# A change to a kernel

A Trainium2 kernel in Tile for eight cores. Each change is traced through the code before it is run; then its result is given, and at the end why.

## The inputs

From the reference program:

~~~python
kernel_name = 'mk_xattn_seq_d2_seqx_r8_a01c1d'
~~~

The reference program's inputs, by name, type and shape, before any split over the cores:

~~~text
x: bfloat16 [2, 512, 128]
ctx_768: bfloat16 [2, 154, 96]
L0_xattn_Wq: bfloat16 [128, 128]
L0_xattn_bq: bfloat16 [128]
L0_xattn_Wk: bfloat16 [96, 128]
L0_xattn_bk: bfloat16 [128]
L0_xattn_Wv: bfloat16 [96, 128]
L0_xattn_bv: bfloat16 [128]
L0_xattn_Wo: bfloat16 [128, 128]
L0_xattn_bo: bfloat16 [128]
L0_xattn_ln_g: bfloat16 [128]
L0_xattn_ln_b: bfloat16 [128]
L0_xattn_W1: bfloat16 [128, 512]
L0_xattn_b1: bfloat16 [512]
L0_xattn_W2: bfloat16 [512, 128]
L0_xattn_b2: bfloat16 [128]
L1_xattn_Wq1: bfloat16 [128, 1024]
L1_xattn_Wk1: bfloat16 [128, 1024]
L1_xattn_Wv1: bfloat16 [128, 1024]
L1_xattn_Wo1: bfloat16 [1024, 128]
L1_xattn_bo1: bfloat16 [128]
L1_xattn_Wq2: bfloat16 [128, 1024]
L1_xattn_Wk2: bfloat16 [96, 1024]
L1_xattn_Wv2: bfloat16 [96, 1024]
L1_xattn_Wo2: bfloat16 [1024, 128]
L1_xattn_bo2: bfloat16 [128]
L1_xattn_Wp: bfloat16 [128, 1024]
L1_xattn_bp: bfloat16 [1024]
L1_xattn_Wf: bfloat16 [512, 128]
L1_xattn_bf: bfloat16 [128]
L1_xattn_g1: bfloat16 [128]
L1_xattn_b1: bfloat16 [128]
L1_xattn_g2: bfloat16 [128]
L1_xattn_b2: bfloat16 [128]
L1_xattn_g3: bfloat16 [128]
L1_xattn_b3: bfloat16 [128]
~~~

## The kernel

This version passes the check below. Parts that the changes do not touch are left out, as marked.

~~~python
import numpy as np
# ... lines 2 to 8 stand in the diff
F32 = mybir.dt.float32
# ... lines 10 to 19 stand in the diff
    bd = (p[:, None] // 32 == p[None, :] // 32).astype(np.float32)
    h = np.arange(16)
    live = (p[:, None] % 32 < 26)
    m0 = ((p[:, None] // 32 == h[None, :] // 4) & live).astype(np.float32)
    m2 = ((p[:, None] // 32 == h[None, :] % 4) & live).astype(np.float32)
    mj = ((p[:, None] // 8) % 4 == np.arange(4)[None, :]).astype(np.float32)
    hm = (p[:, None] // 8 == h[None, :]).astype(np.float32)
    return np.concatenate([bd, m0, m2, mj, hm], axis=1).astype(ml_dtypes.bfloat16)
# ... lines 28 to 32 left out
def kernel(tc, ins, outs):
    nc = tc.nc
    out = outs[0]
    L0 = lambda n: ins["L0_xattn_" + n]
    L1 = lambda n: ins["L1_xattn_" + n]
    groups = [list(range(8))]
    ppid = nc.tensor.partition_id()
    slot0 = nc.tensor.snap((ppid // 4) * 4)
    ctab = nc.inline_tensor(_consts(), name="ctab")
    itab = nc.inline_tensor(_ind4(), name="itab")
    with (
        tc.sbuf_pool(name="w", bufs=1) as wp,
        tc.sbuf_pool(name="a", bufs=1) as ap,
        tc.sbuf_pool(name="d", bufs=2) as dp,
        tc.sbuf_pool(name="e", bufs=5) as ep,
        tc.sbuf_pool(name="f", bufs=1) as fp,
        tc.psum_pool(name="pm", bufs=2) as pm,
# ... lines 50 to 63 stand in the diff
        col = {(n, f is L0): i for i, (n, f) in enumerate(vlist)}
        vc = wp.tile([P, len(vlist)], BF, name="vc")
        rows = wp.tile([1, 5, P], BF, name="rows")
        rlist = [("bo", L0), ("b2", L0), ("bo1", L1), ("bo2", L1), ("bf", L1)]
# ... lines 68 to 86 stand in the diff
        ind4 = wt("ind4", [4, 512], itab[:, :], gp)
# ... lines 88 to 106 stand in the diff
        vload("b3", L1, sp)
        wpp = wt("wpp", [P, 1024], L1("Wp")[:, :], sp)
        bpr = wt("bpr", [4, 2, P], L1("bp").rearrange("(a c f) -> c a f", a=2, c=4), sp)
        wf = wt("wf", [P, 4, P], L1("Wf").rearrange("(c p) f -> p c f", p=P), sp)
        rload("bf", L1, sp)
        bd = cst[:, 0:P]
        m0 = cst[:, 128:144]
        m2 = cst[:, 144:160]
        mj = cst[:, 160:164]
        hm = cst[:, 164:180]
        ones = wp.tile([1, P], BF, name="ones")
        onesc = wp.tile([P, 1], BF, name="onesc")
        nc.vector.memset(onesc[:], 1.0)
# ... lines 120 to 148 stand in the diff
        tcx = misc([96, 2, 80], BF, nm="tcx")
        for i in range(2):
            nc.tensor.transpose(tcx[:, i, 0:77], cx[:, i, :], ident[0:77, 0:77])
        nc.vector.tensor_copy(ctxT[:, 0:154].rearrange("p (a b) -> p a b", a=2), tcx[:, :, 0:77])
# ... lines 153 to 177 stand in the diff
        qbf = qb[:].rearrange("p a b -> p (a b)")
        el = ap.tile([P, 512], BF, name="el")
        e0 = ap.tile([P, 4, 512], BF, name="e0")
        sl = po.tile([P, 512], F32, tag="o", name="sl")
        nc.tensor.matmul(sl[:], lhsT=k0[:, 1, :], rhs=qbf, start=True, stop=True)
        nc.scalar.activation(el[:], sl[:], AF.Exp, scale=sc0)
        for gq in range(2):
            s = pss.tile([P, 2, 512], F32, tag="s", name="s")
            for u in range(2):
# ... lines 187 to 199 stand in the diff
            mm = nc.tensor.matmul(o0[:, j::4, :], lhsT=el[:, j * P:(j + 1) * P], rhs=v0l[:, j::4, :],
                                  start=(j == 0), stop=False, skip_group_check=True)
            if j == 0:
                first = mm
            else:
                after(mm, first)
        for h in range(16):
            g, j = h // 4, h % 4
            nc.tensor.matmul(o0[:, h, :], lhsT=e0[:, g, j * P:(j + 1) * P], rhs=v0m[:, h, :],
                             start=False, stop=(h == 15), skip_group_check=True)
        rall = ap.tile([P, 48, 1], F32, name="rall")
        r0 = rall[:, 0:16]
        nc.vector.reciprocal(r0, o0[:, :, 8:9])
        a0 = ap.tile([P, P], BF, name="a0")
        nc.vector.tensor_tensor(a0[:].rearrange("p (h d) -> p h d", h=16), o0[:, :, 0:8],
                                r0.broadcast_to([P, 16, 8]), op=OP.mult)
        ta = misc([P, P], BF, nm="ta")
        nc.tensor.transpose(ta[:], a0[:], ident)
        aT = ap.tile([P, P], BF, name="aT")
        nc.vector.tensor_scalar(aT[:], ta[:], scalar1=c_("bv", True), scalar2=None, op0=OP.add)
# ... lines 220 to 225 stand in the diff
            nc.vector.bn_stats(st[:], src)
            nc.vector.bn_aggr(mv[:], st[:])
            lv = dp.tile([P, 1], F32, name="lv", tag="lv")
            rs = dp.tile([P, 1], F32, name="rs", tag="rs")
            ln = nc.scalar.activation(lv[:], mv[:, 1:2], AF.Ln, bias=eps[:])
            ex = nc.scalar.activation(rs[:], lv[:], AF.Exp, scale=-0.5)
# ... lines 232 to 237 stand in the diff
            nc.tensor.transpose(tp[:], hn[:], ident)
            hT = ap.tile([P, P], BF, name="hT" + tag)
            nc.vector.tensor_scalar(hT[:], tp[:], scalar1=c_(gname, l0), scalar2=c_(bname, l0),
                                    op0=OP.mult, op1=OP.add)
            return hT
        hT = layernorm_T(ops[:], "ln_g", "ln_b", True, "0", True)
        xo = ap.tile([P, P], F32, name="xo")
        nc.vector.tensor_tensor(xo[:], ops[:], x0[:], op=OP.add)
        hps = po.tile([P, 4, P], F32, tag="o", name="hps")
        nc.tensor.matmul(hps[:].rearrange("p a b -> p (a b)"), lhsT=b1r[:], rhs=ind4[:], start=True, stop=False)
        for c in range(4):
            nc.tensor.matmul(hps[:, c, :], lhsT=w1[:, c * P:(c + 1) * P], rhs=hT[:], start=False, stop=(c == 3))
        hg = ap.tile([P, 4, P], BF, name="hg")
        gl = nc.scalar.activation(hg[:], hps[:], AF.Gelu)
        after(gl, tables["last"])
        tables["last"] = nc.scalar.preload_act_table_set(EXPSET)
# ... lines 254 to 349 stand in the diff
        def scores(g, cp):
            s = pss.tile([P, 2, 512], F32, tag="s", name="s")
            for u in range(2):
# ... lines 353 to 369 stand in the diff
                c = 2 * cp + v
                for i in range(4):
                    mm = nc.tensor.matmul(og[:, i, :], lhsT=es[u][:, v, i * P:(i + 1) * P], rhs=vx[:, c, 4 * g + i, :],
                                          start=(c == 0 and i == 0), stop=(c == 3 and i == 3), skip_group_check=True)
                    if c == 0 and i == 0:
# ... lines 375 to 440 stand in the diff
        with tc.collective(replica_groups=groups, shared_outs=[okall[:]], sems=1) as cc:
# ... lines 442 to 448 stand in the diff
            nc.tensor.matmul(t[:].rearrange("p a b -> p (a b)"), lhsT=bpr[:, base // 4, :], rhs=ind4[:], start=True, stop=False)
            for c in range(4):
                k = base + c
# ... lines 452 to 466 stand in the diff
        nc.tensor.matmul(okps[:], lhsT=onesc[:], rhs=okb[:], start=True, stop=True)
        oki = ap.tile([1, 8], mybir.dt.int32, name="oki")
        okm = ap.tile([1, 1], mybir.dt.int32, name="okm")
# ... lines 470 to 481 stand in the diff
            def ft(shape, name, dt=BF):
                return fp.tile(shape, dt, tag=name, name=name)
            def transposed(src, name, rows_=P, cols=P):
                t = misc([cols, rows_], BF, nm="ftp")
                nc.tensor.transpose(t[:], src, ident)
                o = ft([cols, rows_], name)
                nc.vector.tensor_copy(o[:], t[:])
                return o
            def mm_sb(lhsT, rhs, m, n, name):
                t = misc([m, n], nm="fmm")
                nc.tensor.matmul(t[:], lhsT=lhsT, rhs=rhs, start=True, stop=True)
                o = ft([m, n], name)
                nc.vector.tensor_copy(o[:], t[:])
                return o
            def attend(qT, kT, scale, dst, vals, d):
                n = kT.shape[-1]
                s = misc([P, n], nm="fs")
                nc.tensor.matmul(s[:], lhsT=qT, rhs=kT, start=True, stop=True)
                mx = ft([P, 1], "fmx", F32)
                nm = ft([P, 1], "fnm", F32)
                sm = ft([P, 1], "fsm", F32)
                rc = ft([P, 1], "frc", F32)
                nc.vector.tensor_reduce(mx[:], s[:], axis=X, op=OP.max)
                nc.vector.tensor_scalar(nm[:], mx[:], scalar1=-scale, scalar2=None, op0=OP.mult)
                p = ft([P, n], "fp%d" % n)
                nc.scalar.activation(p[:], s[:], AF.Exp, bias=nm[:], scale=scale, accum_out=sm[:])
                nc.vector.reciprocal(rc[:], sm[:])
                parts = [transposed(p[:, a:min(a + P, n)], "fpT%d" % (a + n), cols=min(P, n - a)) for a in range(0, n, P)]
                o = po.tile([P, d], F32, tag="o", name="fo")
                for i, (pt, v) in enumerate(zip(parts, vals)):
                    nc.tensor.matmul(o[:], lhsT=pt[:], rhs=v, start=(i == 0), stop=(i == len(vals) - 1))
                nc.vector.tensor_scalar(dst, o[:], scalar1=rc[:], scalar2=None, op0=OP.mult)
# ... lines 514 to 526 left out
            with tc.For_i(0, 8, 1) as i:
                xs = ft([P, P], "fxs")
                nc.vector.tensor_copy(xs[:], xg[:, ds(i, 1), :].rearrange("p a f -> p (a f)"))
                cT = ft([96, 160], "fcT")
# ... lines 531 to 534 left out
                qT = ft([P, P], "fqT")
                nc.vector.tensor_scalar(qT[:], t[:], scalar1=c_("bq", True), scalar2=None, op0=OP.add)
                kT = mm_sb(wk0[:], cT[:, 0:154], P, 154, "fkT")
# ... lines 538 to 540 left out
                with tc.For_i(0, 16, 1) as h:
                    qm = ft([P, P], "fqm")
                    nc.vector.tensor_tensor(qm[:], qT[:], hm[:, ds(h, 1)].broadcast_to([P, P]), op=OP.mult)
                    oh = ft([P, 8], "foh")
                    vh = ft([P, 8], "fvh")
                    vl = ft([26, 8], "fvl")
                    nc.vector.tensor_copy(vh[:], vM[:, ds(h * 8, 8)])
                    nc.vector.tensor_copy(vl[:], vL[:, ds(h * 8, 8)])
                    attend(qm[:], kT[:], float(8 ** -0.5), oh[:], [vh[:], vl[:]], 8)
                    nc.vector.tensor_copy(an[:, ds(h * 8, 8)], oh[:])
                t = misc([P, P], BF, nm="fta")
                nc.tensor.transpose(t[:], an[:], ident)
                aT_ = ft([P, P], "faT")
                nc.vector.tensor_scalar(aT_[:], t[:], scalar1=c_("bv", True), scalar2=None, op0=OP.add)
                ops_ = po.tile([P, P], F32, tag="o", name="fops")
                rowbias(ops_[:], "bo", True, False)
                nc.tensor.matmul(ops_[:], lhsT=aT_[:], rhs=wo0[:], start=False, stop=True)
                l0o = ft([P, P], "fl0o", F32)
                nc.vector.tensor_copy(l0o[:], ops_[:])
                hT_ = layernorm_T(l0o[:], "ln_g", "ln_b", True, "f", True)
                hp = pss.tile([P, 4, P], F32, tag="s", name="fhp")
# ... lines 562 to 564 left out
                hg_ = ft([P, 4, P], "fhg")
                nc.scalar.activation(hg_[:], hp[:], AF.Gelu)
                f_ = po.tile([P, P], F32, tag="o", name="ff")
                rowbias(f_[:], "b2", True, False)
                for c in range(4):
                    nc.tensor.matmul(f_[:], lhsT=hg_[:, c, :], rhs=w2[:, c, :], start=False, stop=(c == 3))
                nc.vector.tensor_tensor(l0o[:], l0o[:], xs[:], op=OP.add)
                xr = ft([P, P], "fxr", F32)
                nc.vector.tensor_tensor(xr[:], f_[:], l0o[:], op=OP.add)
                nc.vector.tensor_copy(x1g[:, ds(i, 1), :].rearrange("p a f -> p (a f)"), xr[:])
                xn_ = layernorm_T(xr[:], "g1", "b1", False, "f", False)
                nc.vector.tensor_copy(xng[:, ds(i, 1), :].rearrange("p a f -> p (a f)"), xn_[:])
# ... lines 577 to 584 stand in the diff
                    xq = ft([P, P], "fxq")
                    nc.vector.tensor_copy(xq[:], xb[:, ds(j, 1), :].rearrange("p a f -> p (a f)"))
# ... lines 587 to 617 stand in the diff
                    for base in (4, 0):
                        t = pss.tile([P, 4, P], F32, tag="s", name="fhp")
                        nc.tensor.matmul(t[:].rearrange("p a b -> p (a b)"), lhsT=bpr[:, base // 4, :], rhs=ind4[:], start=True, stop=False)
                        for c in range(4):
                            k = base + c
                            nc.tensor.matmul(t[:, c, :], lhsT=wpp[:, k * P:(k + 1) * P], rhs=xq[:], start=False, stop=(c == 3))
                        hh.append(t)
                    gg_ = ft([P, 4, P], "fhg")
                    nc.scalar.activation(gg_[:], hh[0][:], AF.Gelu)
                    ag_ = ft([P, 4, P], "fag")
                    nc.vector.tensor_tensor(ag_[:], hh[1][:], gg_[:], op=OP.mult)
                    y = po.tile([P, P], F32, tag="o", name="fy3")
                    rowbias(y[:], "bf", True, False)
                    for c in range(4):
                        nc.tensor.matmul(y[:], lhsT=ag_[:, c, :], rhs=wf[:, c, :], start=False, stop=(c == 3))
                    xo_ = ft([P, P], "fxo")
                    nc.vector.tensor_tensor(xo_[:], y[:], xb3[:], op=OP.add)
                    nc.vector.tensor_copy(fout[:, ds(b0 + j, 1), :].rearrange("p a f -> p (a f)"), xo_[:])
# ... lines 636 to 638 left out
~~~

## The check

Each version is built for the chip and then run in the instruction-level simulator with its race detector on. The run must end, and the outputs must be finite and agree with the reference within bounds. A version can fail by a data race, a semaphore race, a deadlock, NaN or inf, wrong values, a read of memory that it has not written, or a refusal by the build. The simulator fills memory that was never written with NaN and refuses most reads of bytes that still belong to an earlier tile. Tile gives a tile its slot at its first write; tiles of one tag take their slots in the order in which the code first writes them, while other ready work may be reordered; a deadlock over slots is found when the kernel is built. The race detector takes semaphore waits and drains, with what follows from them, as order. Queue order serves between TensorE's matmuls and transposes, except in the row-tile case below; on another engine it does not order a compute instruction's write after an earlier compute instruction's read, whatever the distance. It also counts as data races, when nothing orders them, two engines on one PSUM bank and 32-partition quadrant, reads included; two matmuls from different row tiles of one tiling mode into one bank and quadrant; and two Pool instructions in which different Q7 cores both read or both write the same 16 partitions, the cores being counted from each operand's start partition. A wait on an engine's compute instruction covers its earlier compute instructions. Most reads of SBUF or PSUM bytes last written under another tensor's name are refused, padding included.

## Change 1, to the kernel above

~~~diff
--- before.py
+++ after.py
@@ -2,7 +2,6 @@
 import ml_dtypes
 from concourse import mybir
 import concourse.bass as bass
-from concourse.masks import make_identity
 AF = mybir.ActivationFunctionType
 OP = mybir.AluOpType
 BF = mybir.dt.bfloat16
@@ -10,10 +9,16 @@
 P = 128
 SAFE_LO, SAFE_HI = 1e-30, 1e30
 EXPSET = "natural_log_exp_and_others"
+GELUSET = "gelu_and_others"
 def input_shard_spec():
     return {
         "x": ("core_a", ("core_b", "hbm"), None),
         "ctx_768": ("core_a", None, None),
+        "L1_xattn_Wq1": (None, ("core_a", "core_b", "hbm")),
+        "L1_xattn_Wk1": (None, ("core_a", "core_b", "hbm")),
+        "L1_xattn_Wq2": (None, ("core_b", "hbm")),
+        "L1_xattn_Wk2": (None, ("core_b", "hbm")),
+        "L1_xattn_Wv2": (None, ("core_b", "hbm")),
     }
 def _consts():
     p = np.arange(P)
@@ -50,14 +55,21 @@
         tc.psum_pool(name="po", bufs=2) as po,
         tc.psum_pool(name="pss", bufs=2) as pss,
     ):
+        def after(inst, first):
+            tc.add_manual_dep(inst.ins, first.ins.name,
+                              mybir.DependencyInfo(mybir.DependencyClass.NoSync, mybir.DependencyReason.DATA),
+                              reason="order")
         def wt(name, shape, src, eng):
             t = wp.tile(shape, BF, name=name)
-            eng.dma_start(out=t[:], in_=src)
+            last[0] = eng.dma_start(out=t[:], in_=src)
             return t
+        last = [None]
         def row(src, n=1):
             return src[:].rearrange("(a f) -> a f", a=n)
         ident_t = wp.tile([P, P], BF, name="ident")
-        make_identity(nc, ident_t[:])
+        nc.vector.memset(ident_t[:], 0.0)
+        idi = nc.gpsimd.affine_select(out=ident_t[:], in_=ident_t[:], compare_op=OP.not_equal, fill=1.0, base=0,
+                                      pattern=[[-1, P]], channel_multiplier=1)
         ident = ident_t[:]
         vlist = [("bq", L0), ("bv", L0), ("ln_g", L0), ("ln_b", L0),
                  ("g1", L1), ("b1", L1), ("g2", L1), ("b2", L1), ("g3", L1), ("b3", L1)]
@@ -68,19 +80,22 @@
         roff = {n: i for i, (n, f) in enumerate(rlist)}
         def vload(n, f, eng):
             i = col[(n, f is L0)]
-            eng.dma_start(out=vc[:, i:i + 1], in_=f(n)[:].rearrange("(p a) -> p a", a=1))
+            last[0] = eng.dma_start(out=vc[:, i:i + 1], in_=f(n)[:].rearrange("(p a) -> p a", a=1))
         def rload(n, f, eng):
-            eng.dma_start(out=rows[:, roff[n], :], in_=row(f(n)))
+            last[0] = eng.dma_start(out=rows[:, roff[n], :], in_=row(f(n)))
         sp, act, gp = nc.sync, nc.scalar, nc.gpsimd
         cx = wt("cx", [77, 2, 96], ins["ctx_768"][0].rearrange("(p two) f -> p two f", two=2), sp)
         x0 = wt("x0", [P, P], ins["x"][0], act)
         wk0 = wt("wk0", [96, P], L0("Wk")[:, :], sp)
-        cst = wt("cst", [P, 180], ctab[:, :], act)
-        wq0 = wt("wq0", [P, P], L0("Wq")[:, :], sp)
-        vload("bq", L0, act)
+        wq0 = wt("wq0", [P, P], L0("Wq")[:, :], act)
+        cst = wt("cst", [P, 180], ctab[:, :], sp)
+        tables = {"last": nc.scalar.preload_act_table_set(EXPSET)}
+        after(tables["last"], last[0])
+        vload("bq", L0, gp)
+        after(last[0], idi)
+        wv0 = wt("wv0", [96, P], L0("Wv")[:, :], sp)
         vload("bv", L0, gp)
         rload("bo", L0, gp)
-        wv0 = wt("wv0", [96, P], L0("Wv")[:, :], sp)
         vload("ln_g", L0, gp)
         vload("ln_b", L0, gp)
         b1r = wt("b1r", [4, P], row(L0("b1"), 4), gp)
@@ -88,19 +103,19 @@
         rload("b2", L0, gp)
         vload("g1", L1, gp)
         vload("b1", L1, gp)
+        wq1 = wt("wq1", [P, P], L1("Wq1")[:, :], sp)
+        wk1 = wt("wk1", [P, P], L1("Wk1")[:, :], sp)
+        wk2 = wt("wk2", [96, 256], L1("Wk2")[:, :], sp)
+        wq2 = wt("wq2", [P, 256], L1("Wq2")[:, :], sp)
+        wv2 = wt("wv2", [96, 256], L1("Wv2")[:, :], sp)
         wo0 = wt("wo0", [P, P], L0("Wo")[:, :], sp)
-        wk1 = wt("wk1", [P, 1024], L1("Wk1")[:, :], sp)
         w1 = wt("w1", [P, 512], L0("W1")[:, :], sp)
         w2 = wt("w2", [P, 4, P], L0("W2").rearrange("(c p) f -> p c f", p=P), sp)
-        wk2 = wt("wk2", [96, 1024], L1("Wk2")[:, :], sp)
-        wv2 = wt("wv2", [96, 1024], L1("Wv2")[:, :], sp)
-        wq1 = wt("wq1", [P, 1024], L1("Wq1")[:, :], sp)
         wv1 = wt("wv1", [P, 1024], L1("Wv1")[:, :], sp)
         wo1 = wt("wo1", [P, 8, P], L1("Wo1").rearrange("(c p) f -> p c f", p=P), sp)
         rload("bo1", L1, sp)
         vload("g2", L1, sp)
         vload("b2", L1, sp)
-        wq2 = wt("wq2", [P, 1024], L1("Wq2")[:, :], sp)
         wo2 = wt("wo2", [P, 8, P], L1("Wo2").rearrange("(c p) f -> p c f", p=P), sp)
         rload("bo2", L1, sp)
         vload("g3", L1, sp)
@@ -120,29 +135,22 @@
         nc.vector.memset(ones[:], 1.0)
         eps = wp.tile([P, 1], F32, name="eps")
         nc.vector.memset(eps[:], 1e-5)
-        tables = {"last": nc.scalar.preload_act_table_set(EXPSET)}
         v0m = ap.tile([P, 16, 9], BF, name="v0m")
         v0l = ap.tile([P, 16, 9], BF, name="v0l")
-        v2m = ap.tile([P, 16, 65], BF, name="v2m")
-        v2l = ap.tile([P, 16, 65], BF, name="v2l")
         vx = ap.tile([P, 4, 16, 65], BF, name="vx")
-        k2l = ap.tile([P, 8, 64], BF, name="k2l")
         ctxT = ap.tile([96, 160], BF, name="ctxT")
+        KM, KL, VM, VL, XW = 0, 512, 640, 900, 1160
+        xco = ap.tile([P, XW], BF, name="xco")
+        vmo = xco[:, VM:VL].rearrange("p (h d) -> p h d", d=65)
+        vlo = xco[:, VL:XW].rearrange("p (h d) -> p h d", d=65)
         nc.vector.memset(ctxT[:, 154:160], 0.0)
         nc.vector.memset(v0m[:, :, 8:9], 1.0)
-        nc.vector.memset(v2m[:, :, 64:65], 1.0)
+        nc.vector.memset(vmo[:, :, 64:65], 1.0)
         nc.vector.memset(vx[:, :, :, 64:65], 1.0)
-        nc.vector.memset(k2l[:], 0.0)
-        nc.vector.tensor_copy(v0l[:, :, 8:9], m0.unsqueeze(2))
-        nc.vector.tensor_copy(v2l[:, :, 64:65], m2.unsqueeze(2))
         def misc(shape, dt=F32, nm="m"):
             return pm.tile(shape, dt, tag="m", name=nm)
-        def after(inst, first):
-            tc.add_manual_dep(inst.ins, first.ins.name,
-                              mybir.DependencyInfo(mybir.DependencyClass.NoSync, mybir.DependencyReason.DATA),
-                              reason="accumulation group start")
         def rowbias(ps, n, start, stop):
-            nc.tensor.matmul(ps, lhsT=ones[:, :], rhs=rows[:, roff[n], :], start=start, stop=stop)
+            nc.tensor.matmul(ps, lhsT=ones[:, 0:ps.shape[0]], rhs=rows[:, roff[n], :], start=start, stop=stop)
         def c_(n, l0=False):
             i = col[(n, l0)]
             return vc[:, i:i + 1]
@@ -153,25 +161,25 @@
         tx = misc([P, P], BF, nm="tx")
         nc.tensor.transpose(tx[:], x0[:], ident)
         xT = ap.tile([P, P], BF, name="xT")
-        nc.scalar.copy(xT[:], tx[:])
+        nc.vector.tensor_copy(xT[:], tx[:])
         ctxl4 = ap.tile([96, 4, 32], BF, name="ctxl4")
-        nc.vector.tensor_copy(ctxl4[:], ctxT[:, 128:160].unsqueeze(1).broadcast_to([96, 4, 32]))
         ctxL = ctxl4[:].rearrange("p a b -> p (a b)")
         kps = misc([P, 2, P], nm="kps")
         nc.tensor.matmul(kps[:, 0, :], lhsT=wk0[:], rhs=ctxT[:, 0:128], start=True, stop=True)
-        nc.tensor.matmul(kps[:, 1, :], lhsT=wk0[:], rhs=ctxL, start=True, stop=True)
+        nc.tensor.matmul(kps[:, 1, :], lhsT=wk0[:], rhs=ctxT[:, 128:160].unsqueeze(1).broadcast_to([96, 4, 32]),
+                         start=True, stop=True)
         qps = misc([P, P], nm="qps")
         nc.tensor.matmul(qps[:], lhsT=wq0[:], rhs=xT[:], start=True, stop=True)
         k0 = ap.tile([P, 2, P], BF, name="k0")
+        bqm = ap.tile([P, 2], F32, name="bqm")
+        nc.vector.tensor_tensor(bqm[:], mj[:, 2:4], c_("bq", True).broadcast_to([P, 2]), op=OP.mult)
+        mjf = ap.tile([P, 2], F32, name="mjf")
+        nc.vector.tensor_copy(mjf[:], mj[:, 2:4])
         nc.vector.tensor_tensor(k0[:, 1, :], kps[:, 1, :], bd, op=OP.mult)
         nc.scalar.copy(k0[:, 0, :], kps[:, 0, :])
-        bqm = ap.tile([P, 2], F32, name="bqm")
-        nc.vector.tensor_tensor(bqm[:], mj[:, 2:4], c_("bq", True).broadcast_to([P, 2]), op=OP.mult)
         qb = ap.tile([P, 4, P], BF, name="qb")
         nc.vector.scalar_tensor_tensor(qb[:, 0:2], in0=qps[:].unsqueeze(1).broadcast_to([P, 2, P]), scalar=c_("bq", True),
                                        in1=mj[:, 0:2].unsqueeze(2).broadcast_to([P, 2, P]), op0=OP.add, op1=OP.mult)
-        mjf = ap.tile([P, 2], F32, name="mjf")
-        nc.vector.tensor_copy(mjf[:], mj[:, 2:4])
         for j in range(2):
             nc.scalar.activation(qb[:, 2 + j, :], qps[:], AF.Identity, bias=bqm[:, j:j + 1], scale=mjf[:, j:j + 1])
         sc0 = float(8 ** -0.5)
@@ -187,13 +195,55 @@
                 g = gq * 2 + u
                 nc.tensor.matmul(s[:, u, :], lhsT=k0[32 * g:32 * g + 32, 0, :], rhs=qb[32 * g:32 * g + 32, :, :],
                                  start=True, stop=True, tile_position=(32 * g, 0))
-            nc.scalar.activation(e0[:, 2 * gq:2 * gq + 2, :], s[:], AF.Exp, scale=sc0)
+            tables["last"] = nc.scalar.activation(e0[:, 2 * gq:2 * gq + 2, :], s[:], AF.Exp, scale=sc0)
+        nc.vector.tensor_copy(ctxl4[:], ctxT[:, 128:160].unsqueeze(1).broadcast_to([96, 4, 32]))
+        nc.vector.tensor_copy(v0l[:, :, 8:9], m0.unsqueeze(2))
+        nc.vector.tensor_copy(vlo[:, :, 64:65], m2[:, 0:4].unsqueeze(2))
         vps = misc([P, 2, P], nm="vps")
         nc.tensor.matmul(vps[:, 0, :], lhsT=ctxT[:, 0:128], rhs=wv0[:], start=True, stop=True)
         nc.tensor.matmul(vps[:, 1, :], lhsT=ctxL, rhs=wv0[:], start=True, stop=True)
         nc.vector.tensor_copy(v0m[:, :, 0:8], vps[:, 0, :].rearrange("p (h d) -> p h d", h=16))
         nc.vector.tensor_tensor(v0l[:, :, 0:8], vps[:, 1, :].rearrange("p (h d) -> p h d", h=16),
                                 m0.unsqueeze(2).broadcast_to([P, 16, 8]), op=OP.mult)
+        wT = ap.tile([P, 4, P], BF, name="wT")
+        t = misc([P, 4, P], BF, nm="wTp")
+        for i, w in enumerate((wq1[:], wk1[:], wq2[:, 0:P], wq2[:, P:2 * P])):
+            nc.tensor.transpose(t[:, i, :], w, ident)
+            if i == 1:
+                nc.vector.tensor_copy(wT[:, 0:2, :], t[:, 0:2, :])
+        nc.vector.tensor_copy(wT[:, 2:4, :], t[:, 2:4, :])
+        t = misc([P, 2, P], nm="mps")
+        for u in range(2):
+            nc.tensor.matmul(t[:, u, :], lhsT=wT[64 * u:64 * u + 64, 0, :], rhs=wT[64 * u:64 * u + 64, 1, :],
+                             start=True, stop=True, tile_position=(64 * u, 0))
+        mo = ap.tile([P, 2 * P], BF, name="mo")
+        nc.vector.tensor_copy(mo[:], t[:].rearrange("p a b -> p (a b)"))
+        mall = ap.tile([P, 8, 2 * P], BF, name="mall")
+        with tc.collective(replica_groups=groups, shared_outs=[mall[:]], sems=1) as cc:
+            (recv,) = cc.sems
+            cc.remote_dma_broadcast_einops(mall[:], mo[:], remote_sem=recv, repeat="R p f -> S p R f")
+            cc.wait_inc(recv, 16, acquire=[mall[:]])
+        k2 = ap.tile([P, 2, 160], BF, name="k2")
+        t = misc([P, 2, 160], nm="k2ps")
+        for i in range(2):
+            nc.tensor.matmul(t[:, i, :], lhsT=wk2[:, i * P:(i + 1) * P], rhs=ctxT[:], start=True, stop=True)
+        nc.vector.tensor_copy(k2[:], t[:])
+        t = misc([P, 4, P], nm="kkm")
+        t2 = po.tile([P, 4, 32], F32, tag="o", name="kkl")
+        for j in range(4):
+            i, u = j // 2, j % 2
+            sl_ = slice(64 * u, 64 * u + 64)
+            nc.tensor.matmul(t[:, j, :], lhsT=wT[sl_, 2 + i, :], rhs=k2[sl_, i, 0:128], start=True, stop=True,
+                             tile_position=(64 * u, 0))
+            nc.tensor.matmul(t2[:, j, :], lhsT=wT[sl_, 2 + i, :], rhs=k2[sl_, i, 128:160], start=True, stop=True,
+                             tile_position=(64 * u, 0))
+        nc.vector.tensor_copy(xco[:, KM:KL], t[:].rearrange("p a b -> p (a b)"))
+        nc.vector.tensor_copy(xco[:, KL:VM], t2[:].rearrange("p a b -> p (a b)"))
+        t = misc([P, 2, 4, 64], nm="v2ps")
+        nc.tensor.matmul(t[:, 0], lhsT=ctxT[:, 0:128], rhs=wv2[:], start=True, stop=True)
+        nc.tensor.matmul(t[:, 1], lhsT=ctxL, rhs=wv2[:], start=True, stop=True)
+        nc.vector.tensor_copy(vmo[:, :, 0:64], t[:, 0])
+        nc.vector.tensor_tensor(vlo[:, :, 0:64], t[:, 1], m2[:, 0:4].unsqueeze(2).broadcast_to([P, 4, 64]), op=OP.mult)
         o0 = po.tile([P, 16, 9], F32, tag="o", name="o0")
         first = None
         for j in range(4):
@@ -220,6 +270,8 @@
         ops = po.tile([P, P], F32, tag="o", name="ops")
         rowbias(ops[:], "bo", True, False)
         nc.tensor.matmul(ops[:], lhsT=aT[:], rhs=wo0[:], start=False, stop=True)
+        identf = wp.tile([P, P], F32, name="identf")
+        nc.vector.tensor_copy(identf[:], ident)
         def layernorm_T(src, gname, bname, l0, tag, then_gelu):
             st = dp.tile([P, 6], F32, name="st", tag="st")
             mv = dp.tile([P, 2], F32, name="mv", tag="mv")
@@ -232,6 +284,9 @@
             if tables:
                 after(ln, tables["last"])
                 tables["last"] = ex
+                if then_gelu:
+                    tables["last"] = nc.scalar.preload_act_table_set(GELUSET)
+                    after(tables["last"], ex)
             hn = dp.tile([P, P], BF, name="hn", tag="hn")
             nc.vector.tensor_scalar(hn[:], src, scalar1=mv[:, 0:1], scalar2=rs[:], op0=OP.subtract, op1=OP.mult)
             tp = misc([P, P], BF, nm="tp")
@@ -254,96 +309,56 @@
         after(tables["last"], gl)
         fps = po.tile([P, P], F32, tag="o", name="fps")
         rowbias(fps[:], "b2", True, False)
+        nc.tensor.matmul(fps[:], lhsT=identf[:], rhs=xo[:], start=False, stop=False)
         for c in range(4):
             nc.tensor.matmul(fps[:], lhsT=hg[:, c, :], rhs=w2[:, c, :], start=False, stop=(c == 3))
+        xnT = layernorm_T(fps[:], "g1", "b1", False, "1", False)
         x1 = ap.tile([P, P], F32, name="x1")
-        nc.vector.tensor_tensor(x1[:], fps[:], xo[:], op=OP.add)
-        wkT = ap.tile([P, 8, P], BF, name="wkT")
-        t = pss.tile([P, 8, P], BF, tag="s", name="wkps")
-        for i in range(8):
-            nc.tensor.transpose(t[:, i, :], wk1[:, i * P:(i + 1) * P], ident)
-        for i in range(2):
-            nc.scalar.copy(wkT[:, 4 * i:4 * i + 4, :], t[:, 4 * i:4 * i + 4, :])
-        k2 = ap.tile([P, 8, P], BF, name="k2")
-        t = pss.tile([P, 8, P], F32, tag="s", name="k2ps")
-        for i in range(8):
-            nc.tensor.matmul(t[:, i, :], lhsT=wk2[:, i * P:(i + 1) * P], rhs=ctxT[:, 0:128], start=True, stop=True)
-        for i in range(2):
-            nc.scalar.copy(k2[:, 4 * i:4 * i + 4, :], t[:, 4 * i:4 * i + 4, :])
-        t = pss.tile([P, 8, 32], F32, tag="s", name="k2lps")
-        for k in range(8):
-            nc.tensor.matmul(t[:, k, :], lhsT=wk2[:, k * P:(k + 1) * P], rhs=ctxT[:, 128:160], start=True, stop=True)
-        nc.vector.tensor_copy(k2l[0:64, :, 0:32], t[0:64])
-        nc.scalar.copy(k2l[64:128, :, 32:64], t[64:128])
-        t = pss.tile([P, 16, 64], F32, tag="s", name="v2ps")
-        for b in range(2):
-            nc.tensor.matmul(t[:, 8 * b:8 * b + 8, :], lhsT=ctxT[:, 0:128], rhs=wv2[:, 512 * b:512 * b + 512], start=True, stop=True)
-            nc.scalar.copy(v2m[:, 8 * b:8 * b + 8, 0:64], t[:, 8 * b:8 * b + 8, :])
-        t = pss.tile([P, 16, 64], F32, tag="s", name="v2ls")
-        v2t = ap.tile([P, 16, 64], BF, name="v2t")
-        for b in range(2):
-            nc.tensor.matmul(t[:, 8 * b:8 * b + 8, :], lhsT=ctxL, rhs=wv2[:, 512 * b:512 * b + 512], start=True, stop=True)
-            nc.scalar.copy(v2t[:, 8 * b:8 * b + 8, :], t[:, 8 * b:8 * b + 8, :])
-            nc.gpsimd.tensor_tensor(v2l[:, 8 * b:8 * b + 8, 0:64], v2t[:, 8 * b:8 * b + 8, :],
-                                    m2[:, 8 * b:8 * b + 8].unsqueeze(2).broadcast_to([P, 8, 64]), op=OP.mult)
-        xnT = layernorm_T(x1[:], "g1", "b1", False, "1", False)
+        nc.vector.tensor_copy(x1[:], fps[:])
         xall = ap.tile([P, 8, P], BF, name="xall")
         with tc.collective(replica_groups=groups, shared_outs=[xall[:]], sems=1) as cc:
             (recv,) = cc.sems
             cc.remote_dma_broadcast_einops(xall[:], xnT[:], remote_sem=recv, repeat="R p f -> S p R f")
             cc.wait_inc(recv, 16, acquire=[xall[:]])
+        xca = ap.tile([P, 8, XW], BF, name="xca")
         xg = ap.tile([P, 8, P], BF, name="xg")
         cg = ap.tile([96, 8, 160], BF, name="cg")
-        with tc.collective(replica_groups=groups, shared_outs=[xg[:], cg[:]], sems=1) as cc:
+        with tc.collective(replica_groups=groups, shared_outs=[xca[:], xg[:], cg[:]], sems=1) as cc:
             (recv,) = cc.sems
+            cc.remote_dma_broadcast_einops(xca[:], xco[:], remote_sem=recv, repeat="R p f -> S p R f")
             cc.remote_dma_broadcast_einops(xg[:], x0[:], remote_sem=recv, repeat="R p f -> S p R f")
             cc.remote_dma_broadcast_einops(cg[:], ctxT[:], remote_sem=recv, repeat="R p f -> S p R f")
-            cc.wait_inc(recv, 32, acquire=[xg[:], cg[:]])
-        def qproj(w, src, name):
-            q = ap.tile([P, 8, P], BF, name=name)
-            t = pss.tile([P, 8, P], F32, tag="s", name="qps")
-            for k in range(8):
-                nc.tensor.matmul(t[:, k, :], lhsT=w[:, k * P:(k + 1) * P], rhs=src[:], start=True, stop=True)
-                if k == 3:
-                    nc.vector.tensor_copy(q[:, 0:4, :], t[:, 0:4])
-            nc.scalar.copy(q[:, 4:6, :], t[:, 4:6])
-            nc.vector.tensor_copy(q[:, 6:8, :], t[:, 6:8])
-            return q
-        q1 = qproj(wq1, xnT, "q1")
+            cc.wait_inc(recv, 48, acquire=[xca[:], xg[:], cg[:]])
         gT = ap.tile([P, 16, P], BF, name="gT")
         for G in range(2):
-            t = pss.tile([P, 2, 4, P], F32, tag="s", name="gps")
-            for par in range(2):
+            t = pss.tile([P, 8, P], F32, tag="s", name="gps")
+            for v in range(2):
                 for i in range(4):
-                    k = 4 * G + i
-                    nc.tensor.matmul(t[:, par, i, :], lhsT=wkT[64 * par:64 * par + 64, k, :],
-                                     rhs=q1[64 * par:64 * par + 64, k, :],
-                                     start=True, stop=True, tile_position=(64 * par, 0))
-                dst = gT[:, 8 * G + par:8 * G + 8:2, :]
-                if par == 0:
-                    nc.vector.tensor_copy(dst, t[:, par])
+                    h = 8 * G + 4 * v + i
+                    nc.tensor.matmul(t[:, 4 * v + i, :], lhsT=mall[:, h // 2, (h % 2) * P:(h % 2 + 1) * P], rhs=xnT[:],
+                                     start=True, stop=True)
+                src, dst = t[:, 4 * v:4 * v + 4], gT[:, 8 * G + 4 * v:8 * G + 4 * v + 4, :]
+                if v == 0:
+                    nc.vector.tensor_copy(dst, src)
                 else:
-                    nc.scalar.copy(dst, t[:, par])
+                    nc.scalar.copy(dst, src)
         def xslot(c):
             return xall[:, bass.ds(slot0 + c, 1), :].rearrange("p a f -> p (a f)")
-        def vproj(c):
-            for b in range(2):
-                if b == 0:
-                    t = pm.tile([P, 8, 64], F32, tag="m", name="vp")
-                else:
-                    t = po.tile([P, 8, 64], F32, tag="o", name="vp")
-                nc.tensor.matmul(t[:], lhsT=xslot(c), rhs=wv1[:, 512 * b:512 * b + 512], start=True, stop=True)
-                nc.vector.tensor_copy(vx[:, c, 8 * b:8 * b + 8, 0:64], t[:])
+        def vproj(c, b, n=[0]):
+            n[0] += 1
+            t = (pm if n[0] % 2 else po).tile([P, 8, 64], F32, tag="m" if n[0] % 2 else "o", name="vp")
+            nc.tensor.matmul(t[:], lhsT=xslot(c), rhs=wv1[:, 512 * b:512 * b + 512], start=True, stop=True)
+            nc.vector.tensor_copy(vx[:, c, 8 * b:8 * b + 8, 0:64], t[:])
         on = ap.tile([P, 16, 64], BF, name="on")
         oT = ap.tile([P, 8, P], BF, name="oT")
-        def finish_group(ops_, g, on, oT, wo, y):
-            r = rall[:, 16 + 4 * g:20 + 4 * g]
+        def finish_group(ops_, g, base, on, oT, wo, y, ev):
+            r = rall[:, base + 4 * g:base + 4 * g + 4]
             nc.vector.reciprocal(r, ops_[:, :, 64:65])
             nc.vector.tensor_tensor(on[:, 4 * g:4 * g + 4, :], ops_[:, :, 0:64], r.broadcast_to([P, 4, 64]), op=OP.mult)
             t = misc([P, 2, P], BF, nm="oTp")
             for i in range(2):
                 nc.tensor.transpose(t[:, i, :], on[:, 4 * g + 2 * i:4 * g + 2 * i + 2, :].rearrange("p a d -> p (a d)"), ident)
-            nc.vector.tensor_copy(oT[:, 2 * g:2 * g + 2, :], t[:])
+            ev(oT[:, 2 * g:2 * g + 2, :], t[:])
             for i in range(2):
                 k = 2 * g + i
                 nc.tensor.matmul(y, lhsT=oT[:, k, :], rhs=wo[:, k, :], start=False, stop=(k == 7))
@@ -353,17 +368,22 @@
                 nc.tensor.matmul(s[:, u, :], lhsT=xslot(2 * cp + u),
                                  rhs=gT[:, 4 * g:4 * g + 4, :].rearrange("p a b -> p (a b)"), start=True, stop=True)
             e = ep.tile([P, 2, 512], BF, tag="e", name="e")
-            nc.scalar.activation(e[:], s[:], AF.Exp, scale=0.125)
+            tables["last"] = nc.scalar.activation(e[:], s[:], AF.Exp, scale=0.125)
             return e
-        y1 = None
         units = [(g, cp) for g in range(4) for cp in range(2)]
         es = [scores(*units[0]), scores(*units[1])]
-        for c in range(4):
-            vproj(c)
+        vproj(0, 0)
+        vproj(1, 0)
+        es.append(scores(*units[2]))
+        vproj(2, 0)
+        vproj(3, 0)
+        es.append(scores(*units[3]))
+        y1 = None
         og = None
+        vleft = [(c, 1) for c in range(4)]
         for u, (g, cp) in enumerate(units):
-            if u + 2 < len(units):
-                es.append(scores(*units[u + 2]))
+            if u + 4 < len(units):
+                es.append(scores(*units[u + 4]))
             if cp == 0:
                 og = po.tile([P, 4, 65], F32, tag="o", name="og")
             for v in range(2):
@@ -375,66 +395,56 @@
                         first = mm
                     else:
                         after(mm, first)
+            if u < 1:
+                for a in vleft:
+                    vproj(*a)
             if cp == 1:
                 if y1 is None:
                     y1 = misc([P, P], nm="y1")
                     rowbias(y1[:], "bo1", True, False)
-                finish_group(og, g, on, oT, wo1, y1[:])
+                    nc.tensor.matmul(y1[:], lhsT=identf[:], rhs=x1[:], start=False, stop=False)
+                finish_group(og, g, 16, on, oT, wo1, y1[:], nc.vector.tensor_copy)
+        x2T = layernorm_T(y1[:], "g2", "b2", False, "2", False)
         x2 = ap.tile([P, P], F32, name="x2")
-        nc.vector.tensor_tensor(x2[:], y1[:], x1[:], op=OP.add)
-        x2T = layernorm_T(x2[:], "g2", "b2", False, "2", False)
-        q2 = qproj(wq2, x2T, "q2")
         on2 = ap.tile([P, 16, 64], BF, name="on2")
         oT2 = ap.tile([P, 8, P], BF, name="oT2")
         el2 = ap.tile([P, 4, P], BF, name="el2")
+        def xcs(c, lo, n):
+            return xca[:, bass.ds(slot0 + c, 1), lo:lo + n].rearrange("p a f -> p (a f)")
+        e2 = []
         sl2 = po.tile([P, 4, P], F32, tag="o", name="sl2")
-        for k in range(8):
-            u, kk = k % 2, k // 2
-            nc.tensor.matmul(sl2[64 * u:64 * u + 64, kk, :], lhsT=k2l[:, k, :], rhs=q2[:, k, :], start=True, stop=True,
-                             tile_position=(0, 64 * u))
+        for g in range(4):
+            nc.tensor.matmul(sl2[:, g, :], lhsT=xcs(g, KL, P), rhs=x2T[:], start=True, stop=True)
         nc.scalar.activation(el2[:], sl2[:], AF.Exp, scale=0.125)
-        e2 = ap.tile([P, 2, 4, 2, P], BF, name="e2")
         for G in range(2):
             s = pss.tile([P, 2, 4, P], F32, tag="s", name="s2")
-            for par in range(2):
+            for v in range(2):
                 for i in range(4):
-                    k = 4 * G + i
-                    nc.tensor.matmul(s[:, par, i, :], lhsT=k2[64 * par:64 * par + 64, k, :],
-                                     rhs=q2[64 * par:64 * par + 64, k, :], start=True, stop=True,
-                                     tile_position=(64 * par, 0))
-            nc.scalar.activation(e2[:, G].rearrange("p i a t -> p a i t"), s[:], AF.Exp, scale=0.125)
+                    nc.tensor.matmul(s[:, v, i, :], lhsT=xcs(2 * G + v, KM + i * P, P), rhs=x2T[:], start=True, stop=True)
+                e = ep.tile([P, 4, P], BF, tag="e", name="e2")
+                tables["last"] = nc.scalar.activation(e[:], s[:, v], AF.Exp, scale=0.125)
+                e2.append(e)
+        nc.scalar.copy(x2[:], y1[:])
         y2 = misc([P, P], nm="y2")
         rowbias(y2[:], "bo2", True, False)
-        for G in range(2):
-            og = pss.tile([P, 2, 512], F32, tag="s", name="og2")
-            ogv = og[:, :, 0:260].rearrange("p g (h d) -> p g h d", d=65)
-            for u in range(2):
-                g = 2 * G + u
-                nc.tensor.matmul(ogv[:, u], lhsT=el2[:, g, :], rhs=v2l[:, 4 * g:4 * g + 4, :],
-                                 start=True, stop=False, skip_group_check=True)
-                for i in range(4):
-                    h = 4 * g + i
-                    nc.tensor.matmul(ogv[:, u, i, :], lhsT=e2[:, h // 8, (h % 8) // 2, h % 2, :], rhs=v2m[:, h, :],
-                                     start=False, stop=(i == 3), skip_group_check=True)
-            r = rall[:, 32 + 8 * G:40 + 8 * G].rearrange("p (g h) a -> p g h a", g=2)
-            nc.vector.reciprocal(r, ogv[:, :, :, 64:65])
-            nc.vector.tensor_tensor(on2[:, 8 * G:8 * G + 8, :].rearrange("p (g h) d -> p g h d", g=2), ogv[:, :, :, 0:64],
-                                    r.broadcast_to([P, 2, 4, 64]), op=OP.mult)
-            t = po.tile([P, 4, P], BF, tag="o", name="oT2p")
+        nc.tensor.matmul(y2[:], lhsT=identf[:], rhs=x2[:], start=False, stop=False)
+        for g in range(4):
+            og = po.tile([P, 4, 65], F32, tag="o", name="og2")
+            nc.tensor.matmul(og[:], lhsT=el2[:, g, :], rhs=xcs(g, VL, 260).rearrange("p (h d) -> p h d", d=65),
+                             start=True, stop=False, skip_group_check=True)
             for i in range(4):
-                nc.tensor.transpose(t[:, i, :], on2[:, 8 * G + 2 * i:8 * G + 2 * i + 2, :].rearrange("p a d -> p (a d)"), ident)
-            nc.vector.tensor_copy(oT2[:, 4 * G:4 * G + 4, :], t[:])
-            for i in range(4):
-                k = 4 * G + i
-                nc.tensor.matmul(y2[:], lhsT=oT2[:, k, :], rhs=wo2[:, k, :], start=False, stop=(k == 7))
+                nc.tensor.matmul(og[:, i, :], lhsT=e2[g][:, i, :], rhs=xcs(g, VM + 65 * i, 65),
+                                 start=False, stop=(i == 3), skip_group_check=True)
+            finish_group(og, g, 32, on2, oT2, wo2, y2[:], nc.scalar.copy if g >= 2 else nc.vector.tensor_copy)
+        x3T = layernorm_T(y2[:], "g3", "b3", False, "3", True)
         x3 = ap.tile([P, P], F32, name="x3")
-        nc.vector.tensor_tensor(x3[:], y2[:], x2[:], op=OP.add)
+        nc.vector.tensor_copy(x3[:], y2[:])
         ok = ap.tile([P, 48], F32, name="ok")
+        ok2 = ap.tile([P, 48], F32, name="ok2")
         okp = ap.tile([P, 1], F32, name="okp")
         okall = ap.tile([P, 8], F32, name="okall")
         rf = rall[:].rearrange("p a b -> p (a b)")
         nc.gpsimd.tensor_scalar(ok[:], rf, scalar1=SAFE_LO, scalar2=None, op0=OP.is_ge)
-        ok2 = ap.tile([P, 48], F32, name="ok2")
         nc.gpsimd.tensor_scalar(ok2[:], rf, scalar1=SAFE_HI, scalar2=None, op0=OP.is_le)
         nc.gpsimd.tensor_tensor(ok2[:], ok2[:], ok[:], op=OP.mult)
         nc.vector.tensor_reduce(okp[:], ok2[:], axis=mybir.AxisListType.X, op=OP.min)
@@ -442,7 +452,6 @@
             (recv,) = cc.sems
             cc.remote_dma_broadcast_einops(okall[:].unsqueeze(2), okp[:], remote_sem=recv, repeat="R p f -> S p R f")
             cc.wait_inc(recv, 16, acquire=[okall[:]])
-        x3T = layernorm_T(x3[:], "g3", "b3", False, "3", True)
         hgt = po.tile([P, 4, P], F32, tag="o", name="hgt")
         hat = po.tile([P, 4, P], F32, tag="o", name="hat")
         for base, t in ((4, hgt), (0, hat)):
@@ -452,15 +461,22 @@
                 nc.tensor.matmul(t[:, c, :], lhsT=wpp[:, k * P:(k + 1) * P], rhs=x3T[:], start=False, stop=(c == 3))
         gg = ap.tile([P, 4, P], BF, name="gg")
         ag = ap.tile([P, 4, P], BF, name="ag")
-        gl = nc.scalar.activation(gg[:], hgt[:], AF.Gelu)
-        after(gl, tables["last"])
-        nc.vector.tensor_tensor(ag[:], hat[:], gg[:], op=OP.mult)
-        y3 = misc([P, P], nm="y3")
-        rowbias(y3[:], "bf", True, False)
-        for c in range(4):
-            nc.tensor.matmul(y3[:], lhsT=ag[:, c, :], rhs=wf[:, c, :], start=False, stop=(c == 3))
-        xf = ap.tile([P, P], BF, name="xf")
-        nc.vector.tensor_tensor(xf[:], y3[:], x3[:], op=OP.add)
+        y3 = misc([64, 2, P], nm="y3")
+        for e in range(2):
+            rowbias(y3[:, e, :], "bf", e == 0, False)
+        for e in range(2):
+            nc.tensor.matmul(y3[:, e, :], lhsT=identf[:, e::2], rhs=x3[:], start=False, stop=False, skip_group_check=True)
+        for H in range(2):
+            h2 = slice(2 * H, 2 * H + 2)
+            gl = nc.scalar.activation(gg[:, h2, :], hgt[:, h2, :], AF.Gelu)
+            after(gl, tables["last"])
+            nc.vector.tensor_tensor(ag[:, h2, :], hat[:, h2, :], gg[:, h2, :], op=OP.mult)
+            for c in (2 * H, 2 * H + 1):
+                for e in range(2):
+                    nc.tensor.matmul(y3[:, e, :], lhsT=ag[:, c, e::2], rhs=wf[:, c, :], start=False,
+                                     stop=(c == 3 and e == 1), skip_group_check=True)
+        xf = ap.tile([64, 2 * P], BF, name="xf")
+        nc.vector.tensor_copy(xf[:], y3[:].rearrange("p a b -> p (a b)"))
         okb = ap.tile([P, 8], BF, name="okb")
         nc.gpsimd.tensor_copy(okb[:], okall[:])
         okps = misc([1, 8], nm="okps")
@@ -470,12 +486,12 @@
         nc.vector.tensor_copy(oki[:], okps[:])
         nc.vector.tensor_reduce(okm[:], oki[:], axis=mybir.AxisListType.X, op=OP.min)
         okv = nc.values_load(okm[0:1, 0:1], min_val=0, max_val=128)
-        every = ap.tile([P, 8, P], BF, name="every")
+        every = ap.tile([64, 8, 2 * P], BF, name="every")
         with tc.collective(replica_groups=groups, shared_outs=[every[:]], sems=1) as cc:
             (recv,) = cc.sems
             cc.remote_dma_broadcast_einops(every[:], xf[:], remote_sem=recv, repeat="R p f -> S p R f")
             cc.wait_inc(recv, 16, acquire=[every[:]])
-        nc.sync.dma_start(out=out.rearrange("b (r p) f -> p (b r) f", p=P), in_=every[:])
+        nc.sync.dma_start(out=out.rearrange("b (r q e) f -> q (b r) (e f)", q=64, e=2), in_=every[:])
         def fallback():
             ds = bass.ds
             X = mybir.AxisListType.X
@@ -577,8 +593,6 @@
             with tc.For_i(0, 8, 4) as b0:
                 xb = ft([P, 4, P], "fxb")
                 nc.vector.tensor_copy(xb[:], xng[:, ds(b0, 4), :])
-                cT = ft([96, 160], "fcT2")
-                nc.vector.tensor_copy(cT[:], cg[:, ds(b0, 1), :].rearrange("p a f -> p (a f)"))
                 with tc.For_i(0, 4, 1) as j:
                     xi = ft([P, P], "fxi", F32)
                     nc.vector.tensor_copy(xi[:], x1g[:, ds(b0 + j, 1), :].rearrange("p a f -> p (a f)"))
@@ -587,31 +601,31 @@
                     onat = ft([P, 1024], "fon")
                     xbf = xb[:].rearrange("p a f -> p (a f)")
                     with tc.For_i(0, 16, 1) as h:
-                        whs = ft([P, 3, 64], "fwh")
-                        for a, w in enumerate((wq1, wk1, wv1)):
-                            nc.vector.tensor_copy(whs[:, a, :], w[:, ds(h * 64, 64)])
-                        qT = mm_sb(whs[:, 0, :], xq[:], 64, P, "fqh")
-                        kT = mm_sb(whs[:, 1, :], xbf, 64, 512, "fkh")
-                        vs = [mm_sb(xb[:, c, :], whs[:, 2, :], P, 64, "fvh%d" % c) for c in range(4)]
+                        whs = ft([P, 64], "fwh")
+                        mh = ft([P, P], "fmh")
+                        nc.vector.tensor_copy(whs[:], wv1[:, ds(h * 64, 64)])
+                        nc.vector.tensor_copy(mh[:], mall[:].rearrange("p r f -> p (r f)")[:, ds(h * P, P)])
+                        qT = mm_sb(mh[:], xq[:], P, P, "fqh")
+                        vs = [mm_sb(xb[:, c, :], whs[:], P, 64, "fvh%d" % c) for c in range(4)]
                         oh = ft([P, 64], "foh2")
-                        attend(qT[:], kT[:], 0.125, oh[:], [v[:] for v in vs], 64)
+                        attend(qT[:], xbf, 0.125, oh[:], [v[:] for v in vs], 64)
                         nc.vector.tensor_copy(onat[:, ds(h * 64, 64)], oh[:])
                     xb2 = out_proj(onat, wo1, "bo1", xi[:], "fx2")
                     xq = layernorm_T(xb2[:], "g2", "b2", False, "f", False)
                     onat = ft([P, 1024], "fon")
-                    with tc.For_i(0, 16, 1) as h:
-                        whq = ft([P, 64], "fwhq")
-                        whs = ft([96, 2, 64], "fwh2")
-                        nc.vector.tensor_copy(whq[:], wq2[:, ds(h * 64, 64)])
-                        for a, w in enumerate((wk2, wv2)):
-                            nc.vector.tensor_copy(whs[:, a, :], w[:, ds(h * 64, 64)])
-                        qT = mm_sb(whq[:], xq[:], 64, P, "fqh")
-                        kT = mm_sb(whs[:, 0, :], cT[:, 0:154], 64, 154, "fkh2")
-                        vs = [mm_sb(cT[:, 0:128], whs[:, 1, :], P, 64, "fvh0"),
-                              mm_sb(cT[:, 128:154], whs[:, 1, :], 26, 64, "fvhl")]
-                        oh = ft([P, 64], "foh2")
-                        attend(qT[:], kT[:], 0.125, oh[:], [v[:] for v in vs], 64)
-                        nc.vector.tensor_copy(onat[:, ds(h * 64, 64)], oh[:])
+                    with tc.For_i(0, 4, 1) as c:
+                        xs_ = ft([P, XW], "fxc")
+                        nc.vector.tensor_copy(xs_[:], xca[:, ds(b0 + c, 1), :].rearrange("p a f -> p (a f)"))
+                        oc = ft([P, 256], "foc")
+                        for jj in range(4):
+                            kT = ft([P, 154], "fkk")
+                            nc.vector.tensor_copy(kT[:, 0:128], xs_[:, jj * P:jj * P + P])
+                            nc.vector.tensor_copy(kT[:, 128:154], xs_[:, KL + 32 * jj:KL + 32 * jj + 26])
+                            vl = ft([26, 64], "fv2l")
+                            nc.vector.tensor_copy(vl[:], xs_[32 * jj:32 * jj + 26, VL + 65 * jj:VL + 65 * jj + 64])
+                            attend(xq[:], kT[:], 0.125, oc[:, 64 * jj:64 * jj + 64],
+                                   [xs_[:, VM + 65 * jj:VM + 65 * jj + 64], vl[:]], 64)
+                        nc.vector.tensor_copy(onat[:, ds(c * 256, 256)], oc[:])
                     xb3 = out_proj(onat, wo2, "bo2", xb2[:], "fx3")
                     xq = layernorm_T(xb3[:], "g3", "b3", False, "f", True)
                     hh = []
~~~

### Trace

1. Diff by hunk.
 - Imports and shard spec: `make_identity` goes; five L1 weights become shards ([P,128] or 256 columns).
 - Setup: `after` moves up, `last` is recorded; `ident_t` is made by a Vector memset and a Pool `affine_select`.
 - Loads: reordered; `wq1`, `wk1`, `wk2`, `wq2`, `wv2` shrink; the table preload moves.
 - Constants: `xco` [P,1160] with views `vmo`, `vlo`; `k2l`, `v2m`, `v2l` go.
 - Layer 0: copies move; the lhsT `ctxL` use becomes a broadcast rhs.
 - New block: `wT`, `mps`, `mo`, `mall` with a collective, `k2`, `kkm`, `kkl`, `v2ps`; tags "m" and "o".
 - Layer norm: `identf`, Gelu preload; residuals enter PSUM through fp32 `identf`.
 - Attention 1: `gT` from `mall`; `vproj` per half; four score units ahead.
 - Attention 2: `xca` slots read at `slot0 + c`; `e2` on tag "e".
 - Tail: `y3` [64,2,P], `xf`, `every`, output rearrangement.
 - Fallback: reads `mall`, `xca`.

2. Identity. `nc.vector.memset(ident_t[:], 0.0)` writes all of it, `affine_select` rewrites it in place on Pool, SBUF only. Does `after(last[0], idi)` leave the order to a NoSync edge? No: readers of `ident` depend on the tile itself, which Tile tracks. Closed.

3. `xco` bytes before the broadcast: 0:512 and 512:640 come from the two `kkm`/`kkl` copies; `vmo` 640:900 from the ones at d=64 and from `t[:, 0]`; `vlo` 900:1160 from the `m2` copy and the masked product. 4*65 = 260 each, so 640+260 = 900 and 1160 = XW. Every byte is written under `xco`. Closed.

4. `wTp`. Four bf16 transposes of 128 columns make 1 KiB, one bank. `if i == 1: nc.vector.tensor_copy(wT[:, 0:2, :], t[:, 0:2, :])` reads while transposes 2 and 3 write the same bank. Could they collide? They are different engines in one tensor, and Tile serializes a same-bank pair of engines. Closed.

5. `mps`. `t = misc([P, 2, P], nm="mps")` is F32: 2*128*4 = 1024 bytes, one bank. Trip u=0: `lhsT=wT[0:64, 0, :]`, `tile_position=(0, 0)`, K=64, M=128, writes bytes 0:512 of partitions 0 to 127. Trip u=1: `lhsT=wT[64:128, 0, :]`, `tile_position=(64, 0)`, writes bytes 512:1024 of the same partitions. The row tiles are 0 and 64 of one 64-row mode; bank and all four quadrants are common.

6. Does anything order these two? Both read `wT[:, 0:2, :]` from the one Vector copy, so each wait they need is met before the first of them. No instruction on another engine reads `t` between them; the copy into `mo` follows both. The Trainium skill's PSUM page says different row tiles cannot access one bank at the same time and that software has to synchronize them. Tile gives two TensorE instructions queue order alone, which does not serve across row tiles. The disjoint columns do not help, since the rule is by bank and quadrant. This pair is unordered.

7. Do the older row-tiled matmuls contrast? The removed `gps` was [P,2,4,P] F32, 4*128*4 = 2048 bytes per `par`, so row tile 0 and row tile 64 had a bank each. The layer 0 scores `s` [P,2,512] also give each `u` 2048 bytes. The new tile packs both row tiles into one bank, which is a real difference.

8. `kkm` and `kkl`. `t` [P,4,P] F32 is 2048 bytes, one bank; `t2` [P,4,32] is 512 bytes in another. j=0: u=0, row tile 0, writes t cols 0:128, then t2 0:32. j=1: u=1, row tile 64, t cols 128:256, t2 32:64. j=2 returns to row tile 0, and j=3 to row tile 64. All read `k2` and `wT`, ready before j=0; no wait separates j=0 from j=1. The same conflict occurs in two more banks.

9. Bank counts: `pm` 2, `po` 2, `pss` 2 tiles of 2 banks, 8 in all. Is there a slot deadlock? In unit u=0, `og` holds one `po` slot and the four remaining `vproj` calls alternate `pm` and the other `po` slot. `y1` holds one `pm`, `oTp` uses the other. Tag "e": four ahead plus `scores(4)` makes five, `bufs=5`; `scores(5)` follows unit 0's reads. At the tail `hgt` and `hat` take both `po`, `y3` and `okps` both `pm`. None blocks.

10. `y3`. `rowbias(y3[:, e, :], "bf", e == 0, False)`: e=0 clears the bank's bits for two quadrants, e=1 finds clear bits and overwrites columns 128:256. In issue order this is right. K is 1 there and 128 later. `identf[:, e::2]` picks tokens 2q+e, matching `"b (r q e) f -> q (b r) (e f)"`. Closed for values in code order.

11. Collectives: `wait_inc(recv, 48, ...)` follows three broadcasts of 16, and `mall` waits 16 for one. `xca` at `slot0 + c` covers four members with c from 0 to 3. Consistent.

12. Fallback: `vl` copies from partition `32*jj` to 0 with a single input, legal; `mh` reads `h*P` over 8*256 columns, last 15*128+128 = 2048. Closed.

13. Forecast: nothing printed points to a refused build or a slot cycle, so the run should reach the `mps` matmuls. There two row tiles write one bank and quadrant with no wait on any schedule; `kkm` and `kkl` repeat it. The detector is expected to report a data race.

Verdict before the run: it fails with a data race (chance of passing: 4 in 100).

### Result

The version failed with a data race.

~~~text
concourse.bass_interp.WorkerRaceCondition: Worker process crashed during simulation: 1 (exit code 1), 2 (exit code 1), 3 (exit code 1), 4 (exit code 1), 5 (exit code 1), 6 (exit code 1), 7 (exit code 1), 8 (exit code 1)
Worker 1 raised bass_rust.PsumBankConflict: PSUM bank conflict (core 0): PE WRITE(mps_256) and the earlier PE WRITE(mps_256) both use PSUM bank 1, partitions 0-31, and nothing orders them: the earlier instruction is PE instruction #36 and engine PE is only synchronized with PE instructions through #20. PSUM collision: two Tensor Engine matmuls from different row tiles (stationary operands at SBUF partitions 0 and 64, tiling mode 64x128) write the same PSUM bank quadrant (partitions 0-127 and 0-127) without ordering. The PE array runs different row tiles of one tiling mode concurrently; on trn2 [cut]
Prior Instruction I-257 :  PE Matmult out=[dt.float32@mps_256_set:[[256, 128], [1, 128]]] in=[dt.bfloat16@wT_248_set+128:[[512, 64], [1, 128]], dt.bfloat16@wT_248_set:[[512, 64], [1, 128]]] start_tensor_calc=True stop_tensor_calc=True tile_size=(64, 128) tile_position=(0, 0) ldweights=False  layer=timed_kernel
Current Instruction I-258 :  PE Matmult out=[dt.float32@mps_256_set+128:[[256, 128], [1, 128]]] in=[dt.bfloat16@wT_248_set+32896:[[512, 64], [1, 128]], dt.bfloat16@wT_248_set+32768:[[512, 64], [1, 128]]] start_tensor_calc=True stop_tensor_calc=True tile_size=(64, 128) tile_position=(64, 0) ldweights=False  update:S[PE_88]+=2 layer=timed_kernel
Prior Instruction Traceback:
File "kernel.py", line 217, in kernel
nc.tensor.matmul(t[:, u, :], lhsT=wT[64 * u:64 * u + 64, 0, :], rhs=wT[64 * u:64 * u + 64, 1, :],
~~~

## Why change 1 failed

Another version passed the same check. Against the failing version (the hunks that bear on the fault; 2 others are left out):

~~~diff
--- before.py
+++ after.py
@@ -212,12 +212,12 @@
             if i == 1:
                 nc.vector.tensor_copy(wT[:, 0:2, :], t[:, 0:2, :])
         nc.vector.tensor_copy(wT[:, 2:4, :], t[:, 2:4, :])
-        t = misc([P, 2, P], nm="mps")
+        t = pss.tile([P, 2, 512], F32, tag="s", name="mps")
         for u in range(2):
-            nc.tensor.matmul(t[:, u, :], lhsT=wT[64 * u:64 * u + 64, 0, :], rhs=wT[64 * u:64 * u + 64, 1, :],
+            nc.tensor.matmul(t[:, u, 0:P], lhsT=wT[64 * u:64 * u + 64, 0, :], rhs=wT[64 * u:64 * u + 64, 1, :],
                              start=True, stop=True, tile_position=(64 * u, 0))
         mo = ap.tile([P, 2 * P], BF, name="mo")
-        nc.vector.tensor_copy(mo[:], t[:].rearrange("p a b -> p (a b)"))
+        nc.vector.tensor_copy(mo[:].rearrange("p (u f) -> p u f", u=2), t[:, :, 0:P])
         mall = ap.tile([P, 8, 2 * P], BF, name="mall")
         with tc.collective(replica_groups=groups, shared_outs=[mall[:]], sems=1) as cc:
             (recv,) = cc.sems
@@ -228,17 +228,15 @@
         for i in range(2):
             nc.tensor.matmul(t[:, i, :], lhsT=wk2[:, i * P:(i + 1) * P], rhs=ctxT[:], start=True, stop=True)
         nc.vector.tensor_copy(k2[:], t[:])
-        t = misc([P, 4, P], nm="kkm")
-        t2 = po.tile([P, 4, 32], F32, tag="o", name="kkl")
+        t = pss.tile([P, 2, 512], F32, tag="s", name="kk")
+        kkv = t[:, :, 0:320].rearrange("p u (i s) -> p u i s", i=2)
         for j in range(4):
             i, u = j // 2, j % 2
             sl_ = slice(64 * u, 64 * u + 64)
-            nc.tensor.matmul(t[:, j, :], lhsT=wT[sl_, 2 + i, :], rhs=k2[sl_, i, 0:128], start=True, stop=True,
+            nc.tensor.matmul(kkv[:, u, i, :], lhsT=wT[sl_, 2 + i, :], rhs=k2[sl_, i, :], start=True, stop=True,
                              tile_position=(64 * u, 0))
-            nc.tensor.matmul(t2[:, j, :], lhsT=wT[sl_, 2 + i, :], rhs=k2[sl_, i, 128:160], start=True, stop=True,
-                             tile_position=(64 * u, 0))
-        nc.vector.tensor_copy(xco[:, KM:KL], t[:].rearrange("p a b -> p (a b)"))
-        nc.vector.tensor_copy(xco[:, KL:VM], t2[:].rearrange("p a b -> p (a b)"))
+        nc.vector.tensor_copy(xco[:, KM:KL].rearrange("p (i u s) -> p u i s", i=2, u=2), kkv[:, :, :, 0:128])
+        nc.vector.tensor_copy(xco[:, KL:VM].rearrange("p (i u s) -> p u i s", i=2, u=2), kkv[:, :, :, 128:160])
         t = misc([P, 2, 4, 64], nm="v2ps")
         nc.tensor.matmul(t[:, 0], lhsT=ctxT[:, 0:128], rhs=wv2[:], start=True, stop=True)
         nc.tensor.matmul(t[:, 1], lhsT=ctxL, rhs=wv2[:], start=True, stop=True)
~~~

The message names the two `mps` matmuls. `t = misc([P, 2, P], nm="mps")` takes 2·128·4 = 1024 bytes per partition, half of one 2 KiB bank. The loop writes `t[:, u, :]` with `tile_position=(64 * u, 0)`: I-257 from row tile 0 and I-258 from row tile 64, both on partitions 0-127 of bank 1.

Nothing stands between them but queue order. The message says PE is synchronized with PE only through #20, while the earlier write is #36. The deciding rule is in the stated check and on the PSUM page of the Trainium skill: queue order does not serve across row tiles, and different row tiles may not use one bank and quadrant at once.

The repair makes `t = pss.tile([P, 2, 512], F32, tag="s", name="mps")`, where each `u` spans 2048 bytes and so has its own bank; `t[:, u, 0:P]` writes there. That cures the conflict. `kkm` and `kkl` mixed row tiles in the same way (likely next, not run); `kkv[:, u, i, :]` gives each row tile a bank.

The fault is real on the chip too: the Trainium skill reports error 1004 at four or more fp32 columns per matmul, measured for such pairs. These write 128 columns.

The trace in hindsight. The forecast was right. Steps 5 and 6 decided it: same bank, row tiles 0 and 64, no wait between. The message confirms the pair and the missing order; it settles nothing about `kkm` and `kkl` in step 8, which did not run. Step 11 has the totals right, though "`mall` waits 16 for one" is loose: the call only declares the counts 16 and 48, and this core's later accesses to the acquired buffers wait for them. Step 1 is false on `ctxL`: the use that became a broadcast was already the rhs of the `kps` matmul, and the lhsT use in `vps` stays. Step 3 calls its ranges bytes, but 0:512 to 900:1160 are bf16 columns of two bytes each; its coverage holds. Neither slip bears on the race.

To carry over. When matmuls of one tiling mode with different row positions in `tile_position` are packed into one PSUM tile, work out the bytes per row tile: unless each row tile has its own bank or quadrants, or a wait or an explicit drain separates them, queue order does not protect the writes.
